# Up projection moved to split float32r products, the batch mask applied before the G product, and matmul warm-ups at the start of a two-layer LoRA kernel

A Trainium2 kernel in raw Bass, reviewed for correctness before it was run.

## The reference

~~~python
import numpy as np
import jax
import jax.numpy as jnp
def _softmax(x, axis=-1):
    return jax.nn.softmax(x, axis=axis)
def _gelu(x):
    return jax.nn.gelu(x, approximate=True)
def _silu(x):
    return jax.nn.silu(x)
def _sigmoid(x):
    return jax.nn.sigmoid(x)
def _layernorm(x, axis=-1, eps=1e-05):
    m = jnp.mean(x, axis=axis, keepdims=True)
    v = jnp.var(x, axis=axis, keepdims=True)
    return (x - m) / jnp.sqrt(v + eps)
def _scatter_add(tgt, idx, src, axis=0):
    return tgt.at[idx].add(src)
def _segment_sum(src, seg, n):
    return jax.ops.segment_sum(src, seg, n)
kernel_name = 'mk_cond_resid_d2_seqx_r8_14b6c7'
def setup_inputs(seed: int=0):
    np.random.seed(seed)
    _w = jnp.asarray
    def _rec_inputs():
        import jax
        import jax.numpy as jnp
        _rk = jax.random.key(seed)
        x = -0.000125 + 0.9999 * jax.random.normal(jax.random.fold_in(_rk, 1), (64, 32, 512), jnp.float32)
        _lenS = 32 - jax.random.randint(jax.random.fold_in(_rk, 7), (64,), 0, max(1, 32 // 4) + 1, jnp.int32)
        _lenS2 = 32 - jax.random.randint(jax.random.fold_in(_rk, 8), (64,), 0, max(1, 32 // 4) + 1, jnp.int32)
        itok_B_6_15 = jax.random.randint(jax.random.fold_in(_rk, 11), (64,), 6, 16, jnp.int32)
        itok_B_3_7 = jax.random.randint(jax.random.fold_in(_rk, 12), (64,), 3, 8, jnp.int32)
        return (x, itok_B_6_15, itok_B_3_7)
    x, itok_B_6_15, itok_B_3_7 = _rec_inputs()
    def _L0_cond_setup():
        import jax, jax.numpy as jnp
        import numpy as np
        B, S, D_IN, D_OUT = (4, 256, 512, 512)
        RANK, MAX_LORAS = (16, 32)
        key = jax.random.key(seed)
        ks = jax.random.split(key, 6)
        x = jax.random.normal(ks[0], (B, S, D_IN), dtype=jnp.float32)
        adapter_ids = jax.random.randint(ks[1], (B,), 0, MAX_LORAS)
        base_weight = jax.random.normal(ks[2], (D_OUT, D_IN), dtype=jnp.float32) * D_IN ** (-0.5)
        base_bias = jax.random.normal(ks[3], (D_OUT,), dtype=jnp.float32) * 0.01
        lora_A_w = jax.random.normal(ks[4], (MAX_LORAS, RANK, D_IN), dtype=jnp.float32) * D_IN ** (-0.5)
        lora_B_w = jax.random.normal(ks[5], (MAX_LORAS, D_OUT, RANK), dtype=jnp.float32) * RANK ** (-0.5)
        return {'x': x, 'adapter_ids': adapter_ids, 'base_weight': base_weight, 'base_bias': base_bias, 'lora_A_w': lora_A_w, 'lora_B_w': lora_B_w}
    _L0_cond_all = _L0_cond_setup()
    _L0_cond_in = {k: v for k, v in _L0_cond_all.items() if k in ('base_weight', 'base_bias', 'lora_A_w', 'lora_B_w')}
    del _L0_cond_all
    def _L1_cond_setup():
        import jax, jax.numpy as jnp
        import numpy as np
        RANK = 16
        ALPHA = 16.0
        SCALING = ALPHA / RANK
        N_ADAPTERS = 8
        IN_F = 512
        OUT_F = 512
        BATCH = 4
        SEQ = 256
        key = jax.random.key(seed)
        kx, ka, kb, ki = jax.random.split(key, 4)
        x = jax.random.normal(kx, (BATCH, SEQ, IN_F), dtype=jnp.float32)
        A = jax.random.normal(ka, (N_ADAPTERS, OUT_F, RANK), dtype=jnp.float32) * 0.02
        B = jax.random.normal(kb, (N_ADAPTERS, RANK, IN_F), dtype=jnp.float32) * 0.02
        adapter_ids = jax.random.randint(ki, (BATCH,), 0, N_ADAPTERS, dtype=jnp.int32)
        return {'x': x, 'A': A, 'B': B, 'adapter_ids': adapter_ids}
    _L1_cond_all = _L1_cond_setup()
    _L1_cond_in = {k: v for k, v in _L1_cond_all.items() if k in ('A', 'B')}
    del _L1_cond_all
    return {'x': x, 'itok_B_6_15': itok_B_6_15, 'itok_B_3_7': itok_B_3_7, 'L0_cond_base_weight': _L0_cond_in['base_weight'], 'L0_cond_base_bias': _L0_cond_in['base_bias'], 'L0_cond_lora_A_w': _L0_cond_in['lora_A_w'], 'L0_cond_lora_B_w': _L0_cond_in['lora_B_w'], 'L1_cond_A': _L1_cond_in['A'], 'L1_cond_B': _L1_cond_in['B']}
def reference(x, itok_B_6_15, itok_B_3_7, L0_cond_base_weight, L0_cond_base_bias, L0_cond_lora_A_w, L0_cond_lora_B_w, L1_cond_A, L1_cond_B):
    import jax
    import jax.numpy as jnp
    def _L0_cond_ref(x, adapter_ids, base_weight, base_bias, lora_A_w, lora_B_w):
        import jax, jax.numpy as jnp
        import numpy as np
        B, S, D_IN, D_OUT = (4, 256, 512, 512)
        RANK, MAX_LORAS = (16, 32)
        result = jnp.einsum('bsd,od->bso', x, base_weight) + base_bias
        A = lora_A_w[adapter_ids]
        Bw = lora_B_w[adapter_ids]
        h = jnp.einsum('bsd,brd->bsr', x, A)
        lora_out = jnp.einsum('bsr,bor->bso', h, Bw)
        result = result + lora_out
        return result.astype(x.dtype)
    def _L1_cond_ref(x, A, B, adapter_ids):
        import jax, jax.numpy as jnp
        import numpy as np
        RANK = 16
        ALPHA = 16.0
        SCALING = ALPHA / RANK
        N_ADAPTERS = 8
        IN_F = 512
        OUT_F = 512
        BATCH = 4
        SEQ = 256
        B_sel = B[adapter_ids]
        A_sel = A[adapter_ids]
        Bx = jnp.einsum('bni,bri->bnr', x, B_sel)
        out = jnp.einsum('bnr,bor->bno', Bx, A_sel)
        return out * SCALING
    x = x + _L0_cond_ref(x, itok_B_6_15, L0_cond_base_weight, L0_cond_base_bias, L0_cond_lora_A_w, L0_cond_lora_B_w)
    x = x + _L1_cond_ref(x, L1_cond_A, L1_cond_B, itok_B_3_7)
    return x
_drawn_inputs = setup_inputs
def setup_inputs(seed=0):
    import zlib
    import numpy as np
    out = dict(_drawn_inputs(seed))
    spreads = {}
    factors = {'L0_cond_base_bias': 8.0}
    for name, (base, spread) in spreads.items():
        noise = np.random.default_rng([zlib.crc32(name.encode()), seed]).standard_normal(out[name].shape)
        drawn = base * np.exp(spread * noise) if base else spread * noise
        out[name] = jnp.asarray(drawn.astype(out[name].dtype))
    for name, factor in factors.items():
        out[name] = (out[name] * factor).astype(out[name].dtype)
    return out
~~~

## The kernel before

This version passed the check below.

~~~python
from contextlib import ExitStack
import concourse.bass as bass
from concourse import mybir
F32 = mybir.dt.float32
F32R = mybir.dt.float32r
I32 = mybir.dt.int32
ALU = mybir.AluOpType
ACT = mybir.ActivationFunctionType
P = 128
B, S, D = 64, 32, 512
R = 16
N0, N1 = 32, 8
C = D // P
NB = P // S
NBLK = B * S // P
PAIRS = NBLK // 2
L0, L1 = 0, 1
HI, LO = 0, 1
def two_lora_layers(nc, x, ids0, ids1, weight, bias, lora_a, lora_b, l1_a, l1_b, out):
    x_blocks = x.rearrange("(k a) s d -> k (a s) d", a=NB)
    out_blocks = out.rearrange("(k a) s d -> k (a s) d", a=NB)
    ctx = ExitStack()
    with ctx:
        def sb(name, shape, dtype=F32):
            return ctx.enter_context(nc.sbuf_tensor(name, shape, dtype))
        def sem(name):
            return ctx.enter_context(nc.semaphore(name))
        ids = sb("ids", [1, NBLK, 2, NB], I32)
        w_rows = sb("w_rows", [P, C, D])
        a_rows = sb("a_rows", [P, C, D])
        bw_rows = sb("bw_rows", [P, P, R])
        a1_rows = sb("a1_rows", [N1 * C, P, R])
        b1_rows = sb("b1_rows", [P, D])
        bias_all = sb("bias_all", [P, D])
        x_in = sb("x_in", [P, 2, D])
        ident = sb("ident", [P, P])
        batch_mask = sb("batch_mask", [P, NB, S])
        g_mask = sb("g_mask", [P, NB + 1, R])
        first_ranks = sb("first_ranks", [P, NB, R])
        wt_hi = sb("wt_hi", [P, C, D], F32R)
        wt_lo = sb("wt_lo", [P, C, D], F32R)
        table0_rounded = sb("table0_rounded", [P, N0, 2, C, R], F32R)
        table1_rounded = sb("table1_rounded", [P, N1, 2, C, R], F32R)
        table0_exact = sb("table0_exact", [P, N0, C + 1, R])
        table1_exact = sb("table1_exact", [P, N1, C + 1, R])
        b1_cols = sb("b1_cols", [P, C, P])
        c1_sum = sb("c1_sum", [P, C, P])
        bias_b1 = sb("bias_b1", [P, 1])
        bias_b1_terms = sb("bias_b1_terms", [P, D])
        sel_rounded = sb("sel_rounded", [P, 2, 2, C, NB, 2, R], F32R)
        sel_exact = sb("sel_exact", [P, 2, C + 1, NB + 1, 2, R])
        xt = sb("xt", [P, 2, C, 2, P], F32R)
        up_rows = sb("up_rows", [P, 2, D])
        g_sel = sb("g_sel", [P, 2, NB + 1, 2, R])
        u_lo_part = sb("u_lo_part", [P, P])
        u_all = sb("u_all", [P, P])
        u_sel = sb("u_sel", [P, 2, P])
        y = sb("y", [P, 2, D])
        banks = [ctx.enter_context(nc.psum_tensor(f"bank{i}", [P, D], F32)) for i in range(8)]
        XT, RT, G, U, OUT0, OUT1 = 0, 1, 2, 3, 4, 5
        ids_in, a_in, bw_in = sem("ids_in"), sem("a_in"), sem("bw_in")
        w_in = [sem("w_in_first"), sem("w_in_second")]
        a1_in, b1_in, bias_all_in = sem("a1_in"), sem("b1_in"), sem("bias_all_in")
        x_loaded = [sem("x_loaded_even"), sem("x_loaded_odd")]
        y_stored = [sem("y_stored_even"), sem("y_stored_odd")]
        pool_step, zeros_ready = sem("pool_step"), sem("zeros_ready")
        ident_ready, masks_ready = sem("ident_ready"), sem("masks_ready")
        ident_copied = sem("ident_copied")
        filled = sem("filled")
        act_drained = sem("act_drained")
        dve_drained = sem("dve_drained")
        c1_summed, c1_lo_ready = sem("c1_summed"), sem("c1_lo_ready")
        bias_b1_step, bias_b1_ready = sem("bias_b1_step"), sem("bias_b1_ready")
        xt_filled = sem("xt_filled")
        up_filled = sem("up_filled")
        g_filled = sem("g_filled")
        u_filled = sem("u_filled")
        gh_filled = sem("gh_filled")
        out_filled = sem("out_filled")
        xt_hi_ready, xt_lo_ready = sem("xt_hi_ready"), sem("xt_lo_ready")
        up_ready, g_ready = sem("up_ready"), sem("g_ready")
        u_lo_ready, u_all_ready, u_ready = sem("u_lo_ready"), sem("u_all_ready"), sem("u_ready")
        y_ready, xb_ready = sem("y_ready"), sem("xb_ready")
        rounded_ready, exact_ready = sem("rounded_ready"), sem("exact_ready")
        W_FILL, B1_FILL, C1_FILL, A1_FILL, BW_FILL, A_FILL, G_FILL, FILLS = 0, 4, 5, 6, 7, 11, 15, 16
        BY_ACT = [f for f in range(FILLS) if f not in (B1_FILL, BW_FILL, BW_FILL + 2)]
        BY_DVE = [f for f in range(FILLS) if f not in (A1_FILL, BW_FILL + 1, BW_FILL + 3, G_FILL)]
        def bank(f):
            return banks[f % 8]
        def wait_drained(engine, f):
            engine.wait_ge(act_drained, sum(g <= f for g in BY_ACT))
            engine.wait_ge(dve_drained, sum(g <= f for g in BY_DVE))
        block = ctx.enter_context(nc.Block())
        @block.sync
        def _(sp):
            w_view = weight.rearrange("(c p) d -> p c d", p=P)
            for half in range(2):
                cols = slice(half * D // 2, (half + 1) * D // 2)
                sp.dma_start(w_rows[:, :, cols], w_view[:, :, cols]).then_inc(w_in[half], 16)
            sp.dma_start(b1_rows[:, :], l1_b.rearrange("n r d -> (n r) d")).then_inc(b1_in, 16)
            sp.dma_start(a1_rows[:, :, :], l1_a.rearrange("n (c p) r -> (n c) p r", p=P)).then_inc(a1_in, 16)
            sp.dma_start(bw_rows[:, :, :], lora_b.rearrange("n (c p) r -> (n c) p r", p=P)).then_inc(bw_in, 16)
            sp.dma_start(x_in[:, 0, :], x_blocks[0, :, :]).then_inc(x_loaded[0], 16)
            sp.dma_start(a_rows[:, :, :], lora_a.rearrange("(g n) r d -> (n r) g d", g=C)).then_inc(a_in, 16)
            sp.dma_start(x_in[:, 1, :], x_blocks[1, :, :]).then_inc(x_loaded[1], 16)
            def load(k, slot):
                sp.wait_ge(xt_filled, k - 1)
                sp.wait_ge(xb_ready, k - 1)
                sp.dma_start(x_in[:, slot, :], x_blocks[k, :, :]).then_inc(x_loaded[slot], 16)
            def store(k, slot):
                sp.wait_ge(y_ready, k + 1)
                sp.dma_start(out_blocks[k, :, :], y[:, slot, :]).then_inc(y_stored[slot], 16)
            with sp.Fori(0, PAIRS - 1) as i:
                for s in range(2):
                    load(i * 2 + (s + 2), s)
                    store(i * 2 + s, s)
            for s in range(2):
                store(NBLK - 2 + s, s)
            for s in range(2):
                sp.wait_ge(y_stored[s], 16 * (NBLK // 2))
        @block.gpsimd
        def _(pool):
            nc.gpsimd.memset(ident[:, :], 0.0).then_inc(pool_step, 1)
            nc.gpsimd.memset(batch_mask[:, :, :], 1.0).then_inc(pool_step, 1)
            nc.gpsimd.memset(g_mask[:, :, :], 1.0).then_inc(pool_step, 1)
            nc.gpsimd.memset(first_ranks[:, :, :], 1.0).then_inc(pool_step, 1)
            nc.gpsimd.memset(g_sel[:, :, :, :, :], 0.0).then_inc(pool_step, 1)
            nc.gpsimd.memset(sel_exact[:, :, C, NB, :, :], 0.0).then_inc(zeros_ready, 1)
            pool.wait_ge(pool_step, 5)
            nc.gpsimd.affine_select(out=ident[:, :], in_=ident[:, :], compare_op=ALU.not_equal, fill=1.0,
                                    base=0, pattern=[[-1, P]], channel_multiplier=1).then_inc(ident_ready, 1)
            for s in range(2):
                nc.gpsimd.affine_select(out=g_sel[:, s, 0:NB, L0, :], in_=g_sel[:, s, 0:NB, L0, :],
                                        compare_op=ALU.not_equal, fill=1.0, base=0,
                                        pattern=[[-2 * R, NB], [-1, R]],
                                        channel_multiplier=1).then_inc(zeros_ready, 1)
            bands = ((batch_mask[:, :, :], S, S), (g_mask[:, 0:NB, :], R, 2 * R), (first_ranks[:, :, :], R, R))
            for band, columns, height in bands:
                nc.gpsimd.affine_select(out=band, in_=band, compare_op=ALU.is_ge, fill=0.0, base=0,
                                        pattern=[[-S, NB], [0, columns]], channel_multiplier=1).then_inc(pool_step, 1)
            pool.wait_ge(pool_step, 8)
            for band, columns, height in bands:
                nc.gpsimd.affine_select(out=band, in_=band, compare_op=ALU.is_ge, fill=0.0, base=height - 1,
                                        pattern=[[S, NB], [0, columns]], channel_multiplier=-1).then_inc(pool_step, 1)
            pool.wait_ge(pool_step, 11)
            for b in range(NB):
                nc.gpsimd.tensor_tensor(out=g_mask[:, NB, :], in0=g_mask[:, NB, :], in1=first_ranks[:, b, :],
                                        op=ALU.subtract).then_inc(pool_step, 1)
                pool.wait_ge(pool_step, 12 + b)
            pool.sem_inc(masks_ready, 1)
            def add_bias(pair, slot, wait_store=None):
                pool.wait_ge(x_loaded[slot], pair * 16 + 16)
                if wait_store is not None:
                    pool.wait_ge(y_stored[slot], wait_store)
                nc.gpsimd.tensor_tensor(out=y[:, slot, :], in0=x_in[:, slot, :], in1=bias_all[:, :],
                                        op=ALU.add).then_inc(xb_ready, 1)
            pool.wait_ge(bias_all_in, 16)
            for s in range(2):
                add_bias(0, s)
            with pool.Fori(1, PAIRS) as i:
                for s in range(2):
                    add_bias(i, s, wait_store=i * 16)
        def adapters_of(engine, k):
            loads = []
            for layer, n in ((L0, N0), (L1, N1)):
                _, values = nc.values_load_multi_w_load_instructions(
                    ids[0:1, bass.ds(k, 1), layer, :], engines=[engine.engine], min_val=0, max_val=n - 1,
                    skip_runtime_bounds_check_because="the inputs index the adapter tables")
                loads.append(values)
            return loads
        @block.tensor
        def _(pe):
            def fill_room(f):
                if f >= 8:
                    wait_drained(pe, f - 8)
            pe.wait_ge(ident_ready, 1)
            for c in range(C):
                if c % 2 == 0:
                    pe.wait_ge(w_in[c // 2], 16)
                for oc in range(C):
                    last = nc.tensor.transpose(bank(W_FILL + c)[:, oc * P:(oc + 1) * P],
                                               w_rows[:, oc, c * P:(c + 1) * P], ident[:, :])
                last.then_inc(filled, 1)
            pe.wait_ge(b1_in, 16)
            for c in range(C):
                last = nc.tensor.transpose(bank(B1_FILL)[:, c * P:(c + 1) * P], b1_rows[:, c * P:(c + 1) * P],
                                           ident[:, :])
            last.then_inc(filled, 1)
            wait_drained(pe, B1_FILL)
            for c in range(C):
                for oc in range(C):
                    last = nc.tensor.matmul(bank(C1_FILL)[:, c * P:(c + 1) * P], w_rows[:, oc, c * P:(c + 1) * P],
                                            b1_cols[:, oc, :], start=(oc == 0), stop=(oc == C - 1))
            last.then_inc(filled, 1)
            pe.wait_ge(a1_in, 16)
            for r in range(R):
                last = nc.tensor.transpose(bank(A1_FILL)[:, r * N1 * C:(r + 1) * N1 * C], a1_rows[:, :, r],
                                           ident[0:N1 * C, 0:N1 * C])
            last.then_inc(filled, 1)
            pe.wait_ge(bw_in, 16)
            for q in range(4):
                fill_room(BW_FILL + q)
                for r in range(4):
                    last = nc.tensor.transpose(bank(BW_FILL + q)[:, r * P:(r + 1) * P], bw_rows[:, :, 4 * q + r],
                                               ident[:, :])
                last.then_inc(filled, 1)
            pe.wait_ge(a_in, 16)
            for g in range(4):
                fill_room(A_FILL + g)
                for c in range(C):
                    last = nc.tensor.transpose(bank(A_FILL + g)[:, c * P:(c + 1) * P],
                                               a_rows[:, g, c * P:(c + 1) * P], ident[:, :])
                last.then_inc(filled, 1)
            def transpose_x(pair, slot):
                pe.wait_ge(x_loaded[slot], pair * 16 + 16)
                for c in range(C):
                    last = nc.tensor.transpose(banks[XT][:, c * P:(c + 1) * P], x_in[:, slot, c * P:(c + 1) * P],
                                               ident[:, :])
                last.then_inc(xt_filled, 1)
            wait_drained(pe, XT + 8)
            transpose_x(0, 0)
            fill_room(G_FILL)
            wait_drained(pe, BW_FILL + 3)
            for oc in range(C):
                last = nc.tensor.matmul(bank(G_FILL)[:, :], b1_cols[:, oc, :], table0_exact[:, :, oc, :],
                                        start=(oc == 0), stop=(oc == C - 1))
            last.then_inc(filled, 1)
            def base(k, slot, chunks):
                dst = banks[OUT0 + slot][:, :]
                for c in chunks:
                    for n, (part, ws) in enumerate(((HI, wt_hi), (HI, wt_lo), (LO, wt_hi))):
                        nc.tensor.matmul(dst, xt[:, slot, c, part, :], ws[:, c, :], start=(c == 0 and n == 0), stop=False)
            def exact_stage(k, slot, free=True):
                pe.wait_ge(exact_ready, k + 1)
                if free:
                    pe.wait_ge(up_ready, k)
                    pe.wait_ge(g_ready, k)
                for c in range(C):
                    last = nc.tensor.transpose(banks[RT][:, c * P:(c + 1) * P],
                                               sel_exact[:, slot, c, 0:NB, :, :], ident[:, :])
                last.then_inc(up_filled, 1)
                nc.tensor.matmul(banks[G][:, 0:(NB + 1) * R], sel_exact[:, slot, C, 0:NB, :, :],
                                 sel_exact[:, slot, C, :, L1, :], start=True, stop=True).then_inc(g_filled, 1)
            def down(k, slot):
                pe.wait_ge(xt_hi_ready, k + 1)
                pe.wait_ge(xt_lo_ready, k + 1)
                pe.wait_ge(rounded_ready, k + 1)
                for c in range(C):
                    nc.tensor.matmul(banks[U][:, 0:2 * P], sel_rounded[:, slot, HI, c, :, :, :],
                                     xt[:, slot, c, :, :], start=(c == 0), stop=False)
                    last = nc.tensor.matmul(banks[U][:, 0:P], sel_rounded[:, slot, LO, c, :, :, :],
                                            xt[:, slot, c, HI, :], start=False, stop=(c == C - 1))
                last.then_inc(u_filled, 1)
            def add_gh(k, slot):
                pe.wait_ge(u_all_ready, k + 1)
                nc.tensor.matmul(banks[U][:, 2 * P:3 * P], g_sel[:, slot, 0:NB, :, :], u_all[:, :],
                                 start=True, stop=True).then_inc(gh_filled, 1)
            def up(k, slot):
                pe.wait_ge(up_ready, k + 1)
                pe.wait_ge(u_ready, k + 1)
                nc.tensor.matmul(banks[OUT0 + slot][:, :], u_sel[:, slot, :], up_rows[:, slot, :],
                                 start=False, stop=True).then_inc(out_filled, 1)
            def step(pair, slot, y_free=True, ahead=True):
                k = pair * 2 + slot
                if ahead:
                    transpose_x(pair + slot, 1 - slot)
                if y_free:
                    pe.wait_ge(y_ready, k - 1)
                base(k, slot, range(0, C // 2))
                add_gh(k, slot)
                if ahead:
                    exact_stage(k + 1, 1 - slot)
                base(k, slot, range(C // 2, C))
                up(k, slot)
                if ahead:
                    down(k + 1, 1 - slot)
            wait_drained(pe, FILLS - 1)
            pe.wait_ge(xt_hi_ready, 1)
            pe.wait_ge(xt_lo_ready, 1)
            base(0, 0, range(C))
            pe.wait_ge(bias_b1_ready, 2)
            pe.wait_ge(zeros_ready, 3)
            exact_stage(0, 0, free=False)
            down(0, 0)
            transpose_x(0, 1)
            exact_stage(1, 1)
            add_gh(0, 0)
            up(0, 0)
            down(1, 1)
            step(0, 1, y_free=False)
            with pe.Fori(1, PAIRS - 1) as i:
                step(i, 0)
                step(i, 1)
            step(PAIRS - 1, 0)
            step(PAIRS - 1, 1, ahead=False)
        def by_adapter(fill, n):
            return bank(fill)[:, :].rearrange("p (c n r) -> p n c r", c=C, n=n)
        def by_rank(fill, n):
            return bank(fill)[:, :].rearrange("p (r n c) -> p n c r", n=n, c=C)
        @block.scalar
        def _(act):
            for layer, ids_of in ((L0, ids0), (L1, ids1)):
                act.dma_start(ids[0:1, :, layer, :],
                              ids_of.rearrange("(a k b) -> a k b", a=1, b=NB)).then_inc(ids_in, 16)
            act.dma_start(bias_all[:, :], bias.rearrange("(a n) -> a n", a=1).to_broadcast([P, D])).then_inc(bias_all_in, 16)
            def copy(dst, src):
                return nc.scalar.activation(dst, src, ACT.Copy)
            act.wait_ge(ident_ready, 1)
            copy(table1_exact[:, :, C, :], ident[:, :].rearrange("p (n r) -> p n r", r=R)).then_inc(ident_copied, 1)
            for c in range(C):
                act.wait_ge(filled, W_FILL + c + 1)
                copy(wt_hi[:, c, :], bank(W_FILL + c)[:, :]).then_inc(act_drained, 1)
            act.wait_ge(c1_summed, 1)
            copy(table1_rounded[:, :, 0, :, :],
                 c1_sum[:, :, :].rearrange("p c (n r) -> p n c r", r=R)).then_inc(act_drained, 1)
            act.wait_ge(filled, A1_FILL + 1)
            copy(table1_exact[:, :, 0:C, :], by_rank(A1_FILL, N1)).then_inc(act_drained, 1)
            for q in (1, 3):
                act.wait_ge(filled, BW_FILL + q + 1)
                copy(table0_exact[:, :, 0:C, 4 * q:4 * q + 4], by_rank(BW_FILL + q, N0)).then_inc(act_drained, 1)
            for g in range(4):
                act.wait_ge(filled, A_FILL + g + 1)
                copy(table0_rounded[:, g * 8:g * 8 + 8, 0, :, :], by_adapter(A_FILL + g, 8)).then_inc(act_drained, 1)
            def xt_high(k, slot, free=True):
                act.wait_ge(xt_filled, k + 1)
                if free:
                    act.wait_ge(out_filled, k - 1)
                copy(xt[:, slot, :, HI, :], banks[XT][:, :].rearrange("p (c m) -> p c m", c=C)).then_inc(xt_hi_ready, 1)
            def select(k, slot, free=True):
                if free:
                    act.wait_ge(g_filled, k - 1)
                n0, n1 = adapters_of(act, k)
                for b in range(NB):
                    copy(sel_exact[:, slot, :, b, L0, :], table0_exact[:, bass.ds(n0[b], 1), :, :])
                    last = copy(sel_exact[:, slot, :, b, L1, :], table1_exact[:, bass.ds(n1[b], 1), :, :])
                last.then_inc(exact_ready, 1)
            def up_copy(k, slot):
                act.wait_ge(up_filled, k + 1)
                copy(up_rows[:, slot, :], banks[RT][:, :]).then_inc(up_ready, 1)
            def u_low(k, slot):
                act.wait_ge(u_filled, k + 1)
                act.wait_ge(g_ready, k + 1)
                nc.scalar.activation(u_lo_part[:, :], banks[U][:, P:2 * P], ACT.Identity,
                                     bias=g_sel[:, slot, NB, L1, 0:1]).then_inc(u_lo_ready, 1)
            def step(k, slot, free=True):
                select(k + 1, 1 - slot, free)
                u_low(k, slot)
                xt_high(k + 1, 1 - slot, free)
                up_copy(k + 1, 1 - slot)
            xt_high(0, 0, free=False)
            act.wait_ge(filled, G_FILL + 1)
            copy(table0_exact[:, :, C, :], bank(G_FILL)[:, :].rearrange("p (n r) -> p n r", r=R)).then_inc(act_drained, 1)
            act.wait_ge(ids_in, 32)
            act.wait_ge(ident_copied, 1)
            wait_drained(act, G_FILL)
            select(0, 0, free=False)
            up_copy(0, 0)
            step(0, 0, free=False)
            with act.Fori(0, PAIRS - 1) as i:
                step(i * 2 + 1, 1)
                step(i * 2 + 2, 0)
            u_low(NBLK - 1, 1)
        @block.vector
        def _(dve):
            def low(dst, whole, high):
                return nc.vector.tensor_tensor(out=dst, in0=whole, in1=high, op=ALU.subtract)
            for c in range(C):
                dve.wait_ge(act_drained, sum(g <= W_FILL + c for g in BY_ACT))
                low(wt_lo[:, c, :], bank(W_FILL + c)[:, :], wt_hi[:, c, :]).then_inc(dve_drained, 1)
            dve.wait_ge(filled, B1_FILL + 1)
            nc.vector.tensor_copy(b1_cols[:, :, :],
                                  bank(B1_FILL)[:, :].rearrange("p (c m) -> p c m", c=C)).then_inc(dve_drained, 1)
            dve.wait_ge(bias_all_in, 16)
            dve.wait_ge(b1_in, 16)
            nc.vector.tensor_tensor(out=bias_b1_terms[:, :], in0=b1_rows[:, :], in1=bias_all[:, :],
                                    op=ALU.mult).then_inc(bias_b1_step, 1)
            dve.wait_ge(bias_b1_step, 1)
            nc.vector.reduce_sum(bias_b1[:, :], bias_b1_terms[:, :], axis=mybir.AxisListType.X).then_inc(bias_b1_step, 1)
            dve.wait_ge(bias_b1_step, 2)
            dve.wait_ge(zeros_ready, 1)
            for s in range(2):
                nc.vector.tensor_copy(sel_exact[:, s, C, NB, L1, 0:1], bias_b1[:, :]).then_inc(bias_b1_ready, 1)
            dve.wait_ge(filled, C1_FILL + 1)
            dve.wait_ge(dve_drained, sum(g <= B1_FILL for g in BY_DVE))
            nc.vector.tensor_tensor(out=c1_sum[:, :, :], in0=bank(C1_FILL)[:, :].rearrange("p (c m) -> p c m", c=C),
                                    in1=b1_cols[:, :, :], op=ALU.add).then_inc(c1_summed, 1)
            dve.wait_ge(c1_summed, 1)
            dve.wait_ge(act_drained, sum(g <= C1_FILL for g in BY_ACT))
            low(table1_rounded[:, :, 1, :, :], c1_sum[:, :, :].rearrange("p c (n r) -> p n c r", r=R),
                table1_rounded[:, :, 0, :, :]).then_inc(c1_lo_ready, 1)
            dve.wait_ge(c1_lo_ready, 1)
            dve.sem_inc(dve_drained, 1)
            for q in (0, 2):
                dve.wait_ge(filled, BW_FILL + q + 1)
                nc.vector.tensor_copy(table0_exact[:, :, 0:C, 4 * q:4 * q + 4],
                                      by_rank(BW_FILL + q, N0)).then_inc(dve_drained, 1)
            for g in range(4):
                dve.wait_ge(act_drained, sum(h <= A_FILL + g for h in BY_ACT))
                low(table0_rounded[:, g * 8:g * 8 + 8, 1, :, :], by_adapter(A_FILL + g, 8),
                    table0_rounded[:, g * 8:g * 8 + 8, 0, :, :]).then_inc(dve_drained, 1)
            wait_drained(dve, A_FILL + 3)
            dve.wait_ge(ids_in, 32)
            dve.wait_ge(masks_ready, 1)
            def select(k, slot, free=True):
                if free:
                    dve.wait_ge(u_filled, k - 1)
                n0, n1 = adapters_of(dve, k)
                for b in range(NB):
                    nc.vector.tensor_copy(sel_rounded[:, slot, :, :, b, L0, :],
                                          table0_rounded[:, bass.ds(n0[b], 1), :, :, :])
                    last = nc.vector.tensor_copy(sel_rounded[:, slot, :, :, b, L1, :],
                                                 table1_rounded[:, bass.ds(n1[b], 1), :, :, :])
                last.then_inc(rounded_ready, 1)
            def xt_low(k, slot):
                dve.wait_ge(xt_hi_ready, k + 1)
                low(xt[:, slot, :, LO, :], banks[XT][:, :].rearrange("p (c m) -> p c m", c=C),
                    xt[:, slot, :, HI, :]).then_inc(xt_lo_ready, 1)
            def g_masked(k, slot):
                dve.wait_ge(g_filled, k + 1)
                nc.vector.tensor_tensor(out=g_sel[:, slot, :, L1, :],
                                        in0=banks[G][:, 0:(NB + 1) * R].rearrange("p (b r) -> p b r", r=R),
                                        in1=g_mask[:, :, :], op=ALU.mult).then_inc(g_ready, 1)
            def u_sum(k, slot):
                dve.wait_ge(u_lo_ready, k + 1)
                nc.vector.tensor_tensor(out=u_all[:, :], in0=banks[U][:, 0:P], in1=u_lo_part[:, :],
                                        op=ALU.add).then_inc(u_all_ready, 1)
            def u_masked(k, slot):
                dve.wait_ge(gh_filled, k + 1)
                nc.vector.tensor_tensor(out=u_sel[:, slot, :], in0=banks[U][:, 2 * P:3 * P],
                                        in1=batch_mask[:, :, :].rearrange("p b s -> p (b s)"),
                                        op=ALU.mult).then_inc(u_ready, 1)
            def finish(k, slot):
                dve.wait_ge(out_filled, k + 1)
                dve.wait_ge(xb_ready, k + 1)
                nc.vector.tensor_tensor(out=y[:, slot, :], in0=banks[OUT0 + slot][:, :], in1=y[:, slot, :],
                                        op=ALU.add).then_inc(y_ready, 1)
            def step(k, slot, before=True, ahead=True, free=True):
                if ahead:
                    select(k + 1, 1 - slot, free)
                if before:
                    finish(k - 1, 1 - slot)
                u_sum(k, slot)
                if ahead:
                    xt_low(k + 1, 1 - slot)
                u_masked(k, slot)
                if ahead:
                    g_masked(k + 1, 1 - slot)
            xt_low(0, 0)
            select(0, 0, free=False)
            g_masked(0, 0)
            step(0, 0, before=False, free=False)
            with dve.Fori(0, PAIRS - 1) as i:
                step(i * 2 + 1, 1)
                step(i * 2 + 2, 0)
            step(NBLK - 1, 1, ahead=False)
            finish(NBLK - 1, 1)
_INPUTS = ["x", "itok_B_6_15", "itok_B_3_7", "L0_cond_base_weight", "L0_cond_base_bias",
           "L0_cond_lora_A_w", "L0_cond_lora_B_w", "L1_cond_A", "L1_cond_B"]
def kernel(**inputs):
    import numpy as np
    import concourse.bacc as bacc
    from concourse.bass_utils import run_bass_kernel_spmd
    nc = bacc.Bacc("TRN2", target_bir_lowering=False, num_devices=1)
    arrays, args = {}, []
    for name in _INPUTS:
        a = np.ascontiguousarray(inputs[name])
        arrays[f"in_{name}"] = a
        args.append(nc.dram_tensor(f"in_{name}", a.shape, mybir.dt.from_np(a.dtype), kind="ExternalInput").ap())
    out = nc.dram_tensor("out", (B, S, D), F32, kind="ExternalOutput").ap()
    two_lora_layers(nc, *args, out)
    return run_bass_kernel_spmd(nc, [arrays], core_ids=[0]).results[0]["out"]
~~~

## The change

The final up projection used a slow plain float32 matmul per block. The new version splits both operands into a rounded high part and a float32r remainder, and accumulates three float32r products as the base projection already does. ScalarE makes the high parts and VectorE the low parts. The batch mask moves in front of the G product, so that the product's PSUM result can be split directly. Eight matmuls on a zeroed tile at the start bring the TensorE clock up while the first weights load.

~~~diff
--- before.py
+++ after.py
@@ -13,8 +13,9 @@
 C = D // P
 NB = P // S
 NBLK = B * S // P
 PAIRS = NBLK // 2
+WARM_UPS = 8
 L0, L1 = 0, 1
 HI, LO = 0, 1
 def two_lora_layers(nc, x, ids0, ids1, weight, bias, lora_a, lora_b, l1_a, l1_b, out):
     x_blocks = x.rearrange("(k a) s d -> k (a s) d", a=NB)
@@ -49,13 +50,15 @@
         bias_b1_terms = sb("bias_b1_terms", [P, D])
         sel_rounded = sb("sel_rounded", [P, 2, 2, C, NB, 2, R], F32R)
         sel_exact = sb("sel_exact", [P, 2, C + 1, NB + 1, 2, R])
         xt = sb("xt", [P, 2, C, 2, P], F32R)
-        up_rows = sb("up_rows", [P, 2, D])
+        up_rows = sb("up_rows", [P, 2, 2, D], F32R)
         g_sel = sb("g_sel", [P, 2, NB + 1, 2, R])
         u_lo_part = sb("u_lo_part", [P, P])
         u_all = sb("u_all", [P, P])
-        u_sel = sb("u_sel", [P, 2, P])
+        u_own = sb("u_own", [P, P])
+        u_sel = sb("u_sel", [P, 2, P], F32R)
+        warm = sb("warm", [P, P])
         y = sb("y", [P, 2, D])
         banks = [ctx.enter_context(nc.psum_tensor(f"bank{i}", [P, D], F32)) for i in range(8)]
         XT, RT, G, U, OUT0, OUT1 = 0, 1, 2, 3, 4, 5
         ids_in, a_in, bw_in = sem("ids_in"), sem("a_in"), sem("bw_in")
@@ -78,9 +81,11 @@
         gh_filled = sem("gh_filled")
         out_filled = sem("out_filled")
         xt_hi_ready, xt_lo_ready = sem("xt_hi_ready"), sem("xt_lo_ready")
         up_ready, g_ready = sem("up_ready"), sem("g_ready")
-        u_lo_ready, u_all_ready, u_ready = sem("u_lo_ready"), sem("u_all_ready"), sem("u_ready")
+        up_hi_ready, warm_ready = sem("up_hi_ready"), sem("warm_ready")
+        u_lo_part_ready, u_all_ready, u_own_ready = sem("u_lo_part_ready"), sem("u_all_ready"), sem("u_own_ready")
+        u_hi_ready, u_ready = sem("u_hi_ready"), sem("u_ready")
         y_ready, xb_ready = sem("y_ready"), sem("xb_ready")
         rounded_ready, exact_ready = sem("rounded_ready"), sem("exact_ready")
         W_FILL, B1_FILL, C1_FILL, A1_FILL, BW_FILL, A_FILL, G_FILL, FILLS = 0, 4, 5, 6, 7, 11, 15, 16
         BY_ACT = [f for f in range(FILLS) if f not in (B1_FILL, BW_FILL, BW_FILL + 2)]
@@ -172,8 +177,11 @@
         def _(pe):
             def fill_room(f):
                 if f >= 8:
                     wait_drained(pe, f - 8)
+            pe.wait_ge(warm_ready, 1)
+            for _ in range(WARM_UPS):
+                nc.tensor.matmul(bank(G_FILL)[:, 0:P], warm[:, :], warm[:, :], start=True, stop=True)
             pe.wait_ge(ident_ready, 1)
             for c in range(C):
                 if c % 2 == 0:
                     pe.wait_ge(w_in[c // 2], 16)
@@ -251,16 +259,18 @@
                     last = nc.tensor.matmul(banks[U][:, 0:P], sel_rounded[:, slot, LO, c, :, :, :],
                                             xt[:, slot, c, HI, :], start=False, stop=(c == C - 1))
                 last.then_inc(u_filled, 1)
             def add_gh(k, slot):
-                pe.wait_ge(u_all_ready, k + 1)
-                nc.tensor.matmul(banks[U][:, 2 * P:3 * P], g_sel[:, slot, 0:NB, :, :], u_all[:, :],
+                pe.wait_ge(u_own_ready, k + 1)
+                nc.tensor.matmul(banks[U][:, 2 * P:3 * P], g_sel[:, slot, 0:NB, :, :], u_own[:, :],
                                  start=True, stop=True).then_inc(gh_filled, 1)
             def up(k, slot):
                 pe.wait_ge(up_ready, k + 1)
                 pe.wait_ge(u_ready, k + 1)
-                nc.tensor.matmul(banks[OUT0 + slot][:, :], u_sel[:, slot, :], up_rows[:, slot, :],
-                                 start=False, stop=True).then_inc(out_filled, 1)
+                for n, (u_part, r_part) in enumerate(((HI, HI), (HI, LO), (LO, HI))):
+                    last = nc.tensor.matmul(banks[OUT0 + slot][:, :], u_sel[:, u_part, :],
+                                            up_rows[:, slot, r_part, :], start=False, stop=(n == 2))
+                last.then_inc(out_filled, 1)
             def step(pair, slot, y_free=True, ahead=True):
                 k = pair * 2 + slot
                 if ahead:
                     transpose_x(pair + slot, 1 - slot)
@@ -333,36 +343,44 @@
                 for b in range(NB):
                     copy(sel_exact[:, slot, :, b, L0, :], table0_exact[:, bass.ds(n0[b], 1), :, :])
                     last = copy(sel_exact[:, slot, :, b, L1, :], table1_exact[:, bass.ds(n1[b], 1), :, :])
                 last.then_inc(exact_ready, 1)
-            def up_copy(k, slot):
+            def up_high(k, slot):
                 act.wait_ge(up_filled, k + 1)
-                copy(up_rows[:, slot, :], banks[RT][:, :]).then_inc(up_ready, 1)
+                copy(up_rows[:, slot, HI, :], banks[RT][:, :]).then_inc(up_hi_ready, 1)
             def u_low(k, slot):
                 act.wait_ge(u_filled, k + 1)
                 act.wait_ge(g_ready, k + 1)
                 nc.scalar.activation(u_lo_part[:, :], banks[U][:, P:2 * P], ACT.Identity,
-                                     bias=g_sel[:, slot, NB, L1, 0:1]).then_inc(u_lo_ready, 1)
+                                     bias=g_sel[:, slot, NB, L1, 0:1]).then_inc(u_lo_part_ready, 1)
+            def u_high(k, free=True):
+                act.wait_ge(gh_filled, k + 1)
+                if free:
+                    act.wait_ge(out_filled, k)
+                copy(u_sel[:, HI, :], banks[U][:, 2 * P:3 * P]).then_inc(u_hi_ready, 1)
             def step(k, slot, free=True):
                 select(k + 1, 1 - slot, free)
                 u_low(k, slot)
                 xt_high(k + 1, 1 - slot, free)
-                up_copy(k + 1, 1 - slot)
+                u_high(k, free)
+                up_high(k + 1, 1 - slot)
             xt_high(0, 0, free=False)
             act.wait_ge(filled, G_FILL + 1)
             copy(table0_exact[:, :, C, :], bank(G_FILL)[:, :].rearrange("p (n r) -> p n r", r=R)).then_inc(act_drained, 1)
             act.wait_ge(ids_in, 32)
             act.wait_ge(ident_copied, 1)
             wait_drained(act, G_FILL)
             select(0, 0, free=False)
-            up_copy(0, 0)
+            up_high(0, 0)
             step(0, 0, free=False)
             with act.Fori(0, PAIRS - 1) as i:
                 step(i * 2 + 1, 1)
                 step(i * 2 + 2, 0)
             u_low(NBLK - 1, 1)
+            u_high(NBLK - 1)
         @block.vector
         def _(dve):
+            nc.vector.memset(warm[:, :], 0.0).then_inc(warm_ready, 1)
             def low(dst, whole, high):
                 return nc.vector.tensor_tensor(out=dst, in0=whole, in1=high, op=ALU.subtract)
             for c in range(C):
                 dve.wait_ge(act_drained, sum(g <= W_FILL + c for g in BY_ACT))
@@ -420,16 +438,21 @@
                 nc.vector.tensor_tensor(out=g_sel[:, slot, :, L1, :],
                                         in0=banks[G][:, 0:(NB + 1) * R].rearrange("p (b r) -> p b r", r=R),
                                         in1=g_mask[:, :, :], op=ALU.mult).then_inc(g_ready, 1)
             def u_sum(k, slot):
-                dve.wait_ge(u_lo_ready, k + 1)
+                dve.wait_ge(u_lo_part_ready, k + 1)
                 nc.vector.tensor_tensor(out=u_all[:, :], in0=banks[U][:, 0:P], in1=u_lo_part[:, :],
                                         op=ALU.add).then_inc(u_all_ready, 1)
-            def u_masked(k, slot):
-                dve.wait_ge(gh_filled, k + 1)
-                nc.vector.tensor_tensor(out=u_sel[:, slot, :], in0=banks[U][:, 2 * P:3 * P],
+                dve.wait_ge(u_all_ready, k + 1)
+                nc.vector.tensor_tensor(out=u_own[:, :], in0=u_all[:, :],
                                         in1=batch_mask[:, :, :].rearrange("p b s -> p (b s)"),
-                                        op=ALU.mult).then_inc(u_ready, 1)
+                                        op=ALU.mult).then_inc(u_own_ready, 1)
+            def u_split(k):
+                dve.wait_ge(u_hi_ready, k + 1)
+                low(u_sel[:, LO, :], banks[U][:, 2 * P:3 * P], u_sel[:, HI, :]).then_inc(u_ready, 1)
+            def up_low(k, slot):
+                dve.wait_ge(up_hi_ready, k + 1)
+                low(up_rows[:, slot, LO, :], banks[RT][:, :], up_rows[:, slot, HI, :]).then_inc(up_ready, 1)
             def finish(k, slot):
                 dve.wait_ge(out_filled, k + 1)
                 dve.wait_ge(xb_ready, k + 1)
                 nc.vector.tensor_tensor(out=y[:, slot, :], in0=banks[OUT0 + slot][:, :], in1=y[:, slot, :],
@@ -441,14 +464,16 @@
                     finish(k - 1, 1 - slot)
                 u_sum(k, slot)
                 if ahead:
                     xt_low(k + 1, 1 - slot)
-                u_masked(k, slot)
+                u_split(k)
                 if ahead:
                     g_masked(k + 1, 1 - slot)
+                    up_low(k + 1, 1 - slot)
             xt_low(0, 0)
             select(0, 0, free=False)
             g_masked(0, 0)
+            up_low(0, 0)
             step(0, 0, before=False, free=False)
             with dve.Fori(0, PAIRS - 1) as i:
                 step(i * 2 + 1, 1)
                 step(i * 2 + 2, 0)
~~~

## The check

The check is the build for the chip, then a run in the instruction-level simulator with its race detector on. The run must end, and the outputs must be finite and agree with the reference within bounds. The ways it can end:

A. it passes
B. a data race: two accesses to the same memory (SBUF, PSUM or DRAM) that nothing orders, a PSUM bank conflict among them
C. a semaphore race: a wait that different increments can meet, or an increment or clear that is not ordered with a wait and can change what the wait sees
D. deadlock or hang: instructions wait on each other for ever, whether the build finds the cycle, the simulator stops, or the run times out
E. NaN or inf turns up in an output or on the way
F. wrong values: finite, but they differ from the reference by more than the check allows
G. a read of memory that was never written or still holds another tile's data, or an access out of bounds
H. the build refuses the kernel: no space, an operand or instruction that the hardware rules do not allow, or a check of the builder such as low-precision accumulation
I. the chip stops the program with an error

## The review, before the run

**`u_sel` is the riskiest buffer.** Its leading index was the slot and is now the part, so every block reuses it.
- ScalarE writes HI for block k after `act.wait_ge(out_filled, k)`. That count means `up(0)` to `up(k-1)` are complete. Only block 0 skips the wait.
- VectorE writes LO after `u_hi_ready >= k + 1`. Its own `finish(k-1)` also waited for `out_filled >= k`.
- VectorE's read of HI in `u_split(k-1)` precedes `u_ready` k, which `up(k-1)` waited for, so ScalarE's next write is ordered behind it too.
- For `u_sel`, `up(k)` waits only for `u_ready`. That increment follows `u_hi_ready`, so both halves are covered.

**`up_rows` and bank RT.** `up_ready` now comes from VectorE's `up_low`, which follows ScalarE's `up_high`.
- `exact_stage(k+1)` overwrites RT after `up_ready >= k + 1`, so both readers are done. They read one after the other, so the bank has no conflict.
- `up_high(k+1)` reuses the slot of block k-1. `u_high(k)` has already waited for `out_filled >= k`, and block 1 is the first use of slot 1.

**Bank U.** The order within a block is `down`, `u_low`, `u_sum`, `add_gh`, `u_high`, `u_split`, then the next `down`.
- `add_gh` waits for `u_own_ready`, which follows both the ScalarE and the VectorE read.
- `down(k+1)` comes after `up(k)` in TensorE order, and `up(k)` waited for `u_ready >= k + 1`.
- The `start=True` in `add_gh` clears the bank's written-bits only after the `U[0:2P]` sums are complete and read.

**`u_all` and `u_own`.** `dve.wait_ge(u_all_ready, k + 1)` stands between the write and the read on the same engine. The next write of `u_own` follows `u_hi_ready`, which follows `gh_filled`, so `add_gh` has finished reading it.

**Mask algebra.** The L0 columns of `g_sel` are one only at p = 32b + r. The L1 columns are masked to rows 32b to 32b + 31. `g_sel[:, slot, 0:NB]` is therefore block diagonal in the batch. Masking rows of `u_all` by p // 32 gives the same result as masking the output rows. The bias is added in `u_low`, before the mask, so it is kept.

**Counts.** `up_low` runs once in the prologue and in steps 0 to 14, which makes 16; `up(15)` needs 16. `u_high` and `u_split` each run for blocks 0 to 15. The tails call `u_high(NBLK - 1)` and `step(NBLK - 1, 1, ahead=False)`. Each new semaphore is incremented by one engine.

**Deadlock.** In step k TensorE runs `add_gh(k)`, `exact_stage(k+1)`, `up(k)`, `down(k+1)`.
- ScalarE's `u_high(k)` needs only `add_gh(k)`, and its `up_high(k+1)` needs `exact_stage(k+1)`.
- VectorE's `u_split(k)` comes before `g_masked(k+1)` and `up_low(k+1)`.
- `exact_stage(k+1)` needs `up_low(k)` from the previous VectorE step, not the current one. No cycle appears, and the prologue follows the same order.

**Warm-ups.** `warm` is zeroed and signalled before it is read. The results land in bank 7, whose next writer is TensorE itself at `BW_FILL`. No engine reads the bank before `filled` reaches 8. The Trainium skill's TensorE page says matmuls complete in program order, so these overwrites are ordered.

**Build and space.** SBUF use is roughly 130 KiB per partition, and there are 45 semaphores. Both operands of `up` are F32R and are written by instructions with F32R output. Their shapes match those of `base`. Each VectorE instruction has at most one PSUM input.

**Numerics.** Only LO times LO is dropped, as in `base`. The OUT bank group is opened by `base`, and all three `up` products use `start=False`.

The least trusted place is the single-buffered `u_sel`, with its transitive ordering through `u_hi_ready` and `out_filled`. It closes on every trip.

A 91%, B 3%, C 1%, D 1%, E 0.5%, F 1.5%, G 0.5%, H 1%, I 0.5%.

Forecast: A.

## The result

The version passed the check.

## Which parts matter

Each of these was run through the same check:

- the change without its part at lines 255 to 262 (from `pe.wait_ge(u_all_ready, k + 1)`) of the kernel before: was refused by the build ("AssertionError: matmul output free dimension mismatch: expected 1024 (rhs free dimension), but got 512 /   line 493, in kernel: two_lora_layers(nc, *args, out) /   line 176, in two_lora_layers: @block.tensor")

## Why

The version passed the build and the simulator run with the race detector on. The reasons below come from reading the code. Only one variant with a part left out was run, and it speaks to layout alone.

**`u_sel`, now one buffer for all blocks.** Three products of `up(k-1)` read it, and ScalarE's `u_high(k)` overwrites the HI half.
- `u_high(k)` waits with `act.wait_ge(gh_filled, k + 1)` and, after block 0, `act.wait_ge(out_filled, k)`.
- On TensorE, `up(k-1)` stands before `add_gh(k)`. The Trainium skill's TensorE page says matmuls complete in program order, so the first wait already covers `up(k-1)`; the second states the buffer rule directly.
- VectorE's LO write waits for `u_hi_ready`, and `up(k)` waits for `u_ready`, so both halves are complete before any product.
- Raising `u_hi_ready` before the HI copy completes, or letting `up` wait for `u_hi_ready` instead of `u_ready`, would expose a half-written operand (not run).

**`up_rows` and bank RT.** There are now two readers of RT, `up_high` on ScalarE and then `up_low` on VectorE, ordered by `dve.wait_ge(up_hi_ready, k + 1)`. The increment of `up_ready` moved to the second reader. `exact_stage(k+1)` waits for `up_ready >= k + 1` before overwriting RT. Had the increment stayed on `up_high`, TensorE could have overwritten RT under `up_low(0)` in the prologue, where `exact_stage(1)` stands before `add_gh(0)` (not run). In the steps `add_gh(k)` stands first and waits for `u_own_ready`, which VectorE raises after `up_low(k)`.

**Bank U.** ScalarE gained a read here. `u_split` follows it through `u_hi_ready`, and `down(k+1)` follows `up(k)`, which waited for `u_ready >= k + 1`. The `start=True` in `add_gh` comes after `u_own_ready`, so the sums in the first 256 columns have been read by then.

**The prologue.** TensorE's order is `exact_stage(0)`, `down(0)`, `transpose_x(0, 1)`, `exact_stage(1)`, `add_gh(0)`, `up(0)`, `down(1)`.
- `exact_stage(1)` waits for `up_ready >= 1`. VectorE supplies it with `up_low(0, 0)`, which stands before `step(0, 0, ...)`.
- Without that call the first `up_low` would stand after `u_split(0)` in VectorE order. `u_split(0)` waits for `u_high(0)`, which waits for `add_gh(0)`, which stands behind `exact_stage(1)`. That would be a cycle (not run).
- With it, `up_low` runs for blocks 0 to 15, so `up_ready` reaches the 16 that the last `up` needs.

**The moved mask.** The first four groups of `g_sel` are block diagonal by batch: the L0 columns hold a one at p = 32b + r, and `g_mask` limits the L1 columns to rows 32b to 32b + 31. Masking the rows of `u_all` therefore zeroes the same outputs as masking the product did. The bias enters in `u_low`, before the mask. A matrix with entries across batches would not have allowed the move.

**Numerics.** Of the four products of high and low parts, the three keep all but LO times LO, as `base` does. All three use `start=False`, so they add to the group that `base` opened in the OUT bank.

**Warm-ups.** They read a tile that VectorE zeroed and signalled with `warm_ready`. They write bank 7, which TensorE itself fills again at `BW_FILL` before any engine reads it.

**What the partial run decides.** Without the new `add_gh` and `up`, the build stopped at "expected 1024 (rhs free dimension), but got 512". The old index `up_rows[:, slot, :]` now selects both parts. The run shows that the new layout and the new `up` belong together. The old `u_sel[:, slot, :]` still has a legal shape, so that half of the mismatch would not be caught by shape.

The evidence does not settle the margin of the numerical error, which waits are redundant, or whether the change is faster.

## On a chip

The pass does not show that eight warm-up matmuls raise the clock: the Trainium skill's TensorE page describes a free-running window of about 3.4 µs of activity, and nothing shown measures how much of it they fill. Whether the chip rounds float32r as the simulator does, and so gives the same split, rests on nothing shown.

## The review in hindsight

The forecast was right. The deciding step was the trace of `u_sel` from slots to parts, through `u_hi_ready`, `u_ready` and `out_filled`, together with the move of `up_ready` to the second reader of RT.

Half of one statement is wrong: "the prologue follows the same order." In the steps `add_gh(k)` stands before `exact_stage(k+1)`. In the prologue `exact_stage(1, 1)` stands before `add_gh(0, 0)`. The conclusion survives because `up_low(0, 0)` and `g_masked(0, 0)` precede VectorE's first step, and ScalarE's `select(1)` precedes `u_high(0)`, but the review did not trace that order.

A smaller point, not an error, is that the review credits `act.wait_ge(out_filled, k)` for the reuse of HI. `gh_filled >= k + 1` already implies it, because `up(k-1)` stands before `add_gh(k)` on TensorE.

## What to carry to other kernels

When one copy out of PSUM becomes a high part and a remainder on two engines, check that the semaphore that frees the bank is raised by the second reader. When a buffer's leading index changes meaning from slot to part, check every use: the partial run shows one stale index refused by its shape, while another with a still legal shape would not be refused that way. Trace the prologue separately from the loop step, since its instruction order can differ.
